# A change to a kernel

A Trainium2 kernel in raw Bass. Each change is traced through the code before it is run; then its result is given, and at the end why.

## The inputs

The reference program's inputs, by name, type and shape:

~~~text
x: float32 [12500, 128]
src: int32 [200000]
dst: int32 [200000]
edge_weight: float32 [200000]
L0_gnn_W: float32 [1, 128]
L1_gnn_W_n: float32 [4, 128, 64]
L1_gnn_a_src: float32 [4, 64]
L1_gnn_a_dst: float32 [4, 64]
L1_gnn_mlp_W1: float32 [256, 256]
L1_gnn_mlp_b1: float32 [256]
L1_gnn_mlp_W2: float32 [256, 128]
L1_gnn_mlp_b2: float32 [128]
L2_gnn_W: float32 [128, 128]
L2_gnn_b: float32 [128]
L3_gnn_We1: float32 [257, 128]
L3_gnn_be1: float32 [128]
L3_gnn_We2: float32 [128, 128]
L3_gnn_be2: float32 [128]
L3_gnn_Wu1: float32 [256, 128]
L3_gnn_bu1: float32 [128]
L3_gnn_Wu2: float32 [128, 128]
L3_gnn_bu2: float32 [128]
L3_gnn_gamma: float32 [128]
L3_gnn_beta: float32 [128]
~~~

## The kernel

This version passes the check below. Parts that the changes do not touch are left out, as marked.

~~~python
from contextlib import ExitStack
import concourse.bass as bass
from concourse import mybir
F32 = mybir.dt.float32
BF16 = mybir.dt.bfloat16
I32 = mybir.dt.int32
U8 = mybir.dt.uint8
ALU = mybir.AluOpType
ACT = mybir.ActivationFunctionType
AX = mybir.AxisListType
P = 128
N = 12500
F = 128
E = 200000
H = 4
DH = 64
# ... lines 17 to 19 left out
NB = 16
EB = NB * P
B = -(-E // EB)
# ... lines 23 to 25 left out
TILES = -(-E // P)
GR = -(-TILES // 4)
SIZE = [min(4, TILES - 4 * g) for g in range(GR)]
# ... lines 29 to 32 left out
RING = 8
W0, W1, XR = F + 1, H * DH + H + 1, F + 8
GX = 18
assert B <= P and ELAST % P == 64
def one_hot(eng, out, iota, index, weight=None):
    if weight is None:
        return eng.tensor_scalar(out, iota, index, None, ALU.is_equal)
    return eng.tensor_scalar(out, iota, index, weight, ALU.is_equal, ALU.mult)
def prog(nc, a, out, stop=99, debug=False):
# ... lines 42 to 59 left out
    with ExitStack() as top:
        def sb(name, shape, dt=F32, ctx=top):
            return ctx.enter_context(nc.sbuf_tensor(name, shape, dt))
# ... lines 63 to 69 left out
        lr = sb("lr", [P, B, NB], BF16)
        regs = sb("regs", [P, B * NB], I32)
        first = top.enter_context(ExitStack())
        lrf = sb("lrf", [P, B, NB], F32, first)
        wn, vs = sb("wn", [P, H, DH], F32, first), sb("vs", [P, 2 * H], F32, first)
        wb = sb("wb", [P, F], F32, first)
        num = dict(grank=sb("grank", [P, NT], I32, first), gnode=sb("gnode", [P, NT], I32, first), degn=sb("degn", [P, NT], F32, first),
                   rb=sb("rb", [1, NT], I32, first))
        hi = sb("hi", [P, B, NB], F32, first)
        lo = sb("lo", [P, B, NB], F32, first)
        s_g = [top.enter_context(nc.semaphore(f"s_ring{i}")) for i in range(RING)]
        s_in = [top.enter_context(nc.semaphore(f"s_in{i}")) for i in range(3)]
        consts = dict(s_g=s_g, landed=[0] * RING, s_in=s_in, come=[0] * 3, iota=iota, iotap=iotap, ident=ident, ones=ones, eps=eps,
                      idx=idx, lr=lr, regs=regs, lrf=lrf, hi=hi, lo=lo, wb=wb, num=num)
        d = dict(pen=pen_d, rowpen=rowpen_d, lrrow=lrrow_d, wcol=wcol_d, x=t0_d[:, 0:F],
                 deg=deg_d, lrn=lrn_d, t1=t1_d, t2=t2_d, t3=t3_d, xp=xp_d, bd=bd_d)
        with ExitStack() as ctx:
            acc = sb("acc0", [P, 1, RANKS], F32, ctx)
            with nc.psum_tensor("hist", [NT, P], F32) as hist:
                with ExitStack() as ring:
                    rows = sb("rows0", [P, 32, 4, W0], F32, ring)
                    tables = dict(wcol=wcol_d, pen=pen_d, rowpen=rowpen_d, lrrow=lrrow_d, base=base_d, rel=rel_d, qbase=qbase_d,
                                  t0=t0_d, bd=bd_d, xp=xp_d)
# ... lines 93 to 101 stand in the diff
                    return
                node0(nc, sb, acc, wn, vs, consts, a, d)
        first.close()
        if stop <= 2:
            return
        big = sb("big", [P, 2, RANKS])
        edge_soft(nc, sb, H, t1_d, big, None, consts, d)
        if debug:
            dump(nc, big[:, :, :].rearrange("p a r -> p (a r)"), dram("acc1_d", (P, 2 * RANKS), F32))
        if stop <= 3:
            return
        node1(nc, sb, big, dn, dinv, gout, consts, a, d)
        w = {n: sb(f"w_{n}", shape, dt) for n, shape, dt in (
# ... lines 115 to 117 left out
        edge_light(nc, sb, "sum", t2_d, big, dict(consts, dn=dn, w=w, a=a), d)
        node2(nc, sb, big, dinv, w, consts, a, d)
        if stop <= 5:
            return
        edge_light(nc, sb, "mlp", t3_d, big, dict(consts, crow=a["L3_gnn_We1"][2 * F:2 * F + 1, :]), dict(d, dst=bd_d))
        node3(nc, sb, big, gout, w, consts, a, d, out)
def prepare(nc, sb, acc, rows, wn, vs, c, a, d):
    ident, iota, iotap, ones, idx, lr, regs, lrf, hi, lo, wb = (
        c[n] for n in ("ident", "iota", "iotap", "ones", "idx", "lr", "regs", "lrf", "hi", "lo", "wb"))
    full, QT = (B - 1) * EB, NB // 4
    CT, NC = 14, 7
    assert NT == CT * NC and 4 * GX + 4 * CT <= 4 * 32
    flat = rows[:, :, :, :].rearrange("p g t f -> p (g t) f")
    with ExitStack() as ctx:
        def s(name, shape, dt=F32):
            return sb(name, shape, dt, ctx)
        def sem(name):
            return ctx.enter_context(nc.semaphore(name))
# ... lines 136 to 145 left out
        pen = s("pen", [B, NB, P + 1])
# ... lines 147 to 153 left out
        wnT, a2 = s("wnT", [DH, H, F]), s("a2", [DH, 2, H])
# ... lines 155 to 158 left out
        s_iota, s_made, s_idx, s_off, s_tp, s_ev = (sem(n) for n in ("s_iota", "s_made", "s_idx", "s_off", "s_tp", "s_ev"))
        s_src, s_dst, s_w = c["s_in"]
        s_st, s_rb, s_sc, s_wn = (sem(n) for n in ("s_st", "s_rb", "s_sc", "s_wn"))
        PAD, CONST, SRCF, HL, CUM, REST, BASES = range(1, 8)
        s_x, s_xo = [sem(f"s_x{i}") for i in range(4)], [sem(f"s_xo{i}") for i in range(2)]
# ... lines 164 to 177 left out
        def _(e):
            e.iota(ii[:, :], [[1, P]], base=0, channel_multiplier=0).then_inc(s_iota, 1)
            e.iota(ip[:, :], [[1, 1]], base=0, channel_multiplier=1).then_inc(s_iota, 1)
            for g in range(GX):
                b16, q = divmod(g, QT)
                e.wait_ge(s_idx, q + 1)
                for j in range(4):
                    t = 4 * q + j
                    e.indirect_dma_start(rows[:, g, j, 0:F], None, a["x"],
                                         bass.IndirectOffsetOnAxis(ap=idx[:, b16, t:t + 1].bitcast(I32), axis=0)
                                         ).then_inc(c["s_g"][g // 4], 16)
        @block.sync
        def _(e):
# ... lines 191 to 204 left out
            for table, w in ((d["bd"], F), (d["xp"], XR)):
                e.dma_start(table[NP:DRANKS, :].rearrange("(p k) f -> p (k f)", p=P), zero[:, 0:2 * w]).then_inc(s_st, 16)
            e.wait_ge(s_made, CUM)
            e.dma_start(d["pen"].rearrange("(b t) e -> b t e", t=NB), pen[:, :, :]).then_inc(s_st, 16)
            e.wait_ge(s_made, BASES)
            for k in range(2):
                e.dma_start(d["rowpen"][k], rowpen[:, k, :]).then_inc(s_st, 16)
            e.dma_start(d["lrrow"], lrb[:, :]).then_inc(s_st, 16)
            e.wait_ge(s_ev, QT)
            e.dma_start(d["wcol"], wcol[:, :, :].rearrange("p b t -> p (b t)")).then_inc(s_st, 16)
# ... lines 215 to 222 left out
            e.dma_start(d["t0"][(NT - 1) * P:NP, :].rearrange("(t p) f -> p t f", p=P), tail[:, :, :]).then_inc(s_st, 16)
            for i in range(2):
                e.wait_ge(s_xo[i], 16 * len(range(i, NC, 2)))
            e.wait_ge(s_st, 16 * 8)
        @block.scalar
        def _(e):
            e.wait_ge(s_src, 48)
            e.dma_start(wb[:, :], a["L0_gnn_W"][0:1, :].broadcast_to([P, F])).then_inc(s_x[0], 16)
# ... lines 231 to 373 left out
    _, v = nc.values_load_multi_w_load_instructions(ap, engines=(engine,), min_val=0, max_val=most,
                                                    skip_runtime_bounds_check_because="no rank is above N")
    return v
def edge_light(nc, sb, mode, table, acc, c, d):
    mlp = mode == "mlp"
    NR, NS, ND, NW = RING, 4, 4, 2
    PE, DVE, SP = mybir.EngineType.PE, mybir.EngineType.DVE, mybir.EngineType.SP
    NQ = NB // 4
    with ExitStack() as ctx:
        def s(name, shape, dt=F32):
            return sb(f"{name}_{mode}", shape, dt, ctx)
        def ps(name, shape):
            return ctx.enter_context(nc.psum_tensor(f"{name}_{mode}", shape, F32))
        def sem(name):
            return ctx.enter_context(nc.semaphore(f"{name}_{mode}"))
        rows = s("rows", [P, NR, 4, F])
        idx, lr, regs = c["idx"], c["lr"], c["regs"]
        S = s("S", [P, NS, 4, P])
        zb = s("zb", [P, 512], BF16)
        iop = ps("iop", [P, 2, P])
        pn = [ps(f"pn{i}", [P, 512]) for i in range(2)]
        if mlp:
# ... lines 396 to 401 left out
            s_base = sem("s_base")
            s_edge = [sem(f"s_edge{i}") for i in range(NW)]
            s_dw = [sem(f"s_dw{i}") for i in range(ND)]
            s_st, s_ex, s_pre, s_gelu = sem("s_st"), sem("s_ex"), sem("s_pre"), sem("s_gelu")
        else:
# ... lines 407 to 412 left out
            s_w, s_dd, s_p, s_pv = sem("s_w"), sem("s_dd"), sem("s_p"), sem("s_pv")
        s_g, landed = c["s_g"], list(c["landed"])
        s_init, s_S, s_mm, s_add = sem("s_init"), sem("s_S"), sem("s_mm"), sem("s_add")
# ... lines 416 to 421 left out
        def _(e):
# ... lines 423 to 441 left out
            e.dma_start(crowb[:, :], c["crow"].broadcast_to([P, F])).then_inc(s_base, 16)
            e.dma_start(w[:, :, :].rearrange("p b t -> p (b t)"), d["wcol"]).then_inc(s_base, 16)
            for g in range(GR):
                b, q = divmod(g, NQ)
                if q == 0:
                    if b >= NW:
                        e.wait_ge(s_ex, (b - NW + 1) * NQ)
                    e.dma_start(lrb[:, b % NW, :], d["lrrow"][b:b + 1, :].broadcast_to([P, EB])).then_inc(s_edge[b % NW], 16)
                    r0 = load_values(nc, SP, regs[BASE:BASE + 1, b * NB:(b + 1) * NB], N)
                if g >= ND:
                    e.wait_ge(s_ex, g - ND + 1)
# ... lines 453 to 455 left out
        def _(e):
            for g in range(GR):
                if g >= NR:
                    e.wait_ge(s_mm, g - NR + 1)
                b, q = divmod(g, NQ)
                for j in range(SIZE[g]):
                    t = 4 * q + j
                    e.indirect_dma_start(rows[:, g % NR, j, :], None, table,
                                         bass.IndirectOffsetOnAxis(ap=idx[:, b, t:t + 1].bitcast(I32), axis=0)
                                         ).then_inc(s_g[g % NR], 16)
# ... lines 466 to 473 left out
        def _(e):
            e.wait_ge(s_init, 1)
# ... lines 476 to 485 left out
            def expand(g):
                sw, nw = windows(g)
                e.wait_ge(sw, nw)
                if g >= 2:
                    e.wait_ge(s_pre, g - 1)
                e.wait_ge(s_st, g + 1)
                for j in range(SIZE[g]):
                    last = e.matmul(pre[g % 2][:, j, :], ST[:, g % 2, j, :], dw[:, g % ND, j, :], start=True, stop=True)
                last.then_inc(s_ex, 1)
            def place(g, r0):
                if g >= 2:
                    e.wait_ge(s_add, g - 1)
                e.matmul(pn[g % 2][:, :], zb[:, 0:P], zb[:, :], start=True, stop=False)
                e.wait_ge(s_S, g + 1)
                if mlp:
                    e.wait_ge(s_gelu, g + 1)
                else:
                    sg, ng = gathered(g)
                    e.wait_ge(sg, ng)
                for j in range(SIZE[g]):
                    last = e.matmul(pn[g % 2][:, bass.ds(r0[j], P)], rows[:, g % NR, j, :], S[:, g % NS, j, :],
                                    start=False, stop=(j == SIZE[g] - 1))
                last.then_inc(s_mm, 1)
# ... lines 509 to 511 left out
            for i in range(GR + lag):
                g = i - lag
                if mlp and i + 1 < GR:
# ... lines 515 to 522 left out
        def _(e):
            e.tensor_copy(iop[:, 0, :], c["iota"][:, :])
            if mlp:
                e.wait_ge(s_base, 32)
                e.tensor_copy(iop[:, 1, :], crowb[:, :])
            e.memset(zb[:, :], 0.0)
            e.drain().then_inc(s_init, 1)
            if not mlp:
                wt = c["w"]
                e.wait_ge(s_w, 16 * 14)
                e.tensor_copy(be9[:, :], be2[:, :].broadcast_to([P, 9]))
# ... lines 534 to 541 left out
                for i in range(3):
                    e.tensor_scalar(mask[:, 3 + i:4 + i], p9, float(i), None, ALU.is_equal)
# ... lines 544 to 578 left out
            def spread(g):
# ... lines 580 to 582 left out
                if g >= 2:
                    e.wait_ge(s_ex, g - 1)
                n = SIZE[g]
                one_hot(e, ST[:, g % 2, 0:n, :].rearrange("p t e -> p (t e)"),
                        lrb[:, b % NW, 4 * q * P:(4 * q + n) * P], c["iotap"][:, 0:1]).then_inc(s_st, 1)
            def hot(g):
                b, q = divmod(g, NQ)
                if g >= NS:
                    e.wait_ge(s_mm, g - NS + 1)
                n = SIZE[g]
                e.tensor_tensor(S[:, g % NS, 0:n, :], iop[:, 0, :].unsqueeze(1).broadcast_to([P, n, P]),
                                lr[:, b, 4 * q:4 * q + n].unsqueeze(2).broadcast_to([P, n, P]),
                                ALU.is_equal).then_inc(s_S, 1)
            def finish(g):
                sg, ng = gathered(g)
                e.wait_ge(sg, ng)
                b, q = divmod(g, NQ)
                for j in range(SIZE[g]):
                    t = 4 * q + j
                    e.scalar_tensor_tensor(rows[:, g % NR, j, :], iop[:, 1, :], w[:, b, t:t + 1], rows[:, g % NR, j, :],
                                           ALU.mult, ALU.add)
                e.wait_ge(s_ex, g + 1)
                e.drain()
                v = rows[:, g % NR, 0:SIZE[g], :]
                e.tensor_tensor(v, v, pre[g % 2][:, 0:SIZE[g], :], ALU.add).then_inc(s_pre, 1)
            def add(g, r0):
                e.drain()
                e.wait_ge(s_mm, g + 1)
                w = acc[:, 1, bass.ds(r0, 4 * P)]
                e.tensor_tensor(w, w, pn[g % 2][:, :], ALU.add).then_inc(s_add, 1)
# ... lines 613 to 617 left out
            for i in range(GR + lag):
                if i + 1 < GR:
                    hot(i + 1)
                if mlp and i < GR:
                    finish(i)
                if mlp and i + 2 < GR:
                    spread(i + 2)
                g = i - lag
                if g < 0:
                    continue
                if g % 16 == 0:
                    most = min(16, GR - g)
                    r0 = load_values(nc, DVE, regs[QB:QB + 1, g:g + most], N)
                add(g, r0[g % 16])
            e.drain()
    for g in range(GR):
        c["landed"][g % NR] += 16 * SIZE[g]
CHAIN = ("score", "scoreT", "scan1", "row1", "scanI", "col1", "scan2", "row2", "scanJ", "col2", "scan3", "exp",
# ... lines 636 to 642 stand in the diff
    first = [sum(sizes[:b]) for b in range(NBAT)]
    batch = [b for b in range(NBAT) for _ in range(sizes[b])]
    assert len(batch) == GR
    blocks = 2 if gat else 1
    wid = H * DH if gat else F
    width = W1 if gat else W0
    NR, NS, LB = 2 * GB, 2 if gat else 4, 8
    AHEAD = NR - 2
    STEPS = 6
    count = [TB if gat else min(4 * n, TILES - 4 * f) for f, n in zip(first, sizes)]
    fetched = [min(4 * n, TILES - 4 * f) for f, n in zip(first, sizes)]
    PE, DVE, SP = mybir.EngineType.PE, mybir.EngineType.DVE, mybir.EngineType.SP
    ident, ones, idx, lr, regs = c["ident"], c["ones"], c["idx"], c["lr"] if heads > 1 else c["lrf"], c["regs"]
    with ExitStack() as ctx:
        def s(name, shape, dt=F32):
            return sb(f"{name}_h{heads}", shape, dt, ctx)
        def ps(name, shape):
            return ctx.enter_context(nc.psum_tensor(f"{name}_h{heads}", shape, F32))
        def sem(name):
            return ctx.enter_context(nc.semaphore(f"{name}_h{heads}"))
        rows = s("rows", [P, NR, 4, width]) if gat else c["rows"]
        early = 0 if gat else GX
        S = s("S", [P, NS, 4, P])
        zb = s("zb", [P, 512], BF16)
        pen = s("pen", [P, 2, P + 1])
        cap = s("cap", [P, P + 1])
        sc = s("sc", [P, TB, heads])
        f, g1, wr = s("f", [P, P]), s("g1", [P, P]), s("wr", [P, P])
        col = s("col", [P, 1])
        alpha = s("alpha", [P, blocks])
        wc = s("wc", [P, 2, TB * heads])
        al = s("al", [1, heads])
        line = s("line", [1, TB * heads])
        class Line:
            def __init__(self, n):
                k = n + 1
# ... lines 679 to 691 stand in the diff
        scT, rp, cp, ap = small[:, 0:P], small[0:1, P:2 * P], small[:, 2 * P:2 * P + 1], small[:, 2 * P + 8:2 * P + 8 + blocks]
        wp = ps("wp", [P, 2, TB * heads])
        if gat:
            lrb = s("lrb", [P, 2, LB * P], U8)
            dw = s("dw", [P, 2, TB, 3 * H // 2])
# ... lines 697 to 708 stand in the diff
            nump = ps("np", [P, 512])
# ... lines 710 to 716 stand in the diff
        def signal(b):
            return c["s_g"][b - NBAT] if NBAT - b < len(last_sizes) else s_gb[b % 2]
        def landed(b):
            if NBAT - b < len(last_sizes):
                return signal(b), c["landed"][b - NBAT] + 16 * fetched[b]
            own = [fetched[k] if gat else max(0, fetched[k] - max(0, 4 * GX - 4 * first[k])) for k in range(b % 2, b + 1, 2)]
            return signal(b), 16 * sum(own)
        def stages(i):
            b = 0 if i < 0 else batch[i] + 1 if i < GR else NBAT
            if b == NBAT:
                return []
            span = min(STEPS, sizes[b - 1] if b else STEPS)
            k = i - (first[b] - span)
            return [(b, step) for step in range(k * STEPS // span, (k + 1) * STEPS // span)] if k >= 0 else []
        def counted(i):
            return [] if gat or i < 0 else [g for g in ((2 * i, 2 * i + 1) if i < HEAD else (i + HEAD,)) if g < GR]
        @block.sync
        def _(e):
            for b in range(NBAT):
                n, have, t0 = count[b], fetched[b], 4 * first[b]
                if gat:
                    for k in range(0, have, LB):
                        m = (t0 + k) // LB
                        many = min(LB, have - k)
                        if m >= 2:
                            e.wait_ge(s_st, (m - 1) * LB // 4)
                        e.dma_start(lrb[:, m % 2, :], d["lrrow"].rearrange("(o b) e -> o (b e)", o=1)[:, m * LB * P:(m + 1) * LB * P]
                                    .broadcast_to([P, LB * P])).then_inc(s_lrb[m % 2], 16)
                        if k == 0 and b >= 2:
                            e.wait_ge(s_ex, first[b - 1])
# ... lines 747 to 749 left out
                if b >= 2:
                    e.wait_ge(s_chain, at(b - 2, "norm"))
                for h in range(heads):
                    e.dma_start(pen[h:n * heads:heads, b % 2, :], d["pen"][t0:t0 + n, :]).then_inc(s_pen[b % 2], 16)
                if b == 0 or n < TB:
                    e.wait_ge(s_init, 1)
                for k in range(2):
                    for h in range(heads):
# ... lines 758 to 760 left out
            if hist is not None:
# ... lines 762 to 765 left out
        def _(e):
            for g in range(early, GR):
                if g >= NR:
                    e.wait_ge(s_mm, g - NR + 1)
                for j in range(SIZE[g]):
                    b16, t = divmod(4 * g + j, NB)
                    e.indirect_dma_start(rows[:, g % NR, j, :], None, table,
                                         bass.IndirectOffsetOnAxis(ap=idx[:, b16, t:t + 1].bitcast(I32), axis=0)
                                         ).then_inc(signal(batch[g]), 16)
        @block.scalar
        def _(e):
            def caps(b):
                R, L = count[b] * heads, lines[b]
                e.wait_ge(s_pen[b % 2], 16 * 3 * heads * (b // 2 + 1))
                if b > 0:
                    e.wait_ge(s_chain, at(b - 1, "norm"))
                e.activation(cap[0:R, :], pen[0:R, b % 2, :], ACT.Relu)
                e.activation(L.cap[:, :], row_pen(b)[:, 0, :, :].rearrange("o h k -> o (h k)"), ACT.Relu)
            def exps(b):
                R = count[b] * heads
                e.wait_ge(s_chain, at(b, "scan3"))
                e.activation(al[:, :], al[:, :], ACT.Exp)
                e.activation(wr[0:R, :], wr[0:R, :], ACT.Exp)
                e.drain().then_inc(s_chain, 1)
            def weights(b):
                R = count[b] * heads
                e.wait_ge(s_chain, at(b, "wT"))
                e.copy(wc[:, b % 2, 0:R], wp[:, b % 2, 0:R])
                e.drain().then_inc(s_chain, 1)
            def scale(g):
# ... lines 796 to 805 stand in the diff
                for b, step in stages(i):
                    if step == 0:
                        caps(b)
                    if step == 0 and b == 0 and not gat:
                        e.wait_ge(s_init, 1)
                        for k in range(0, RANKS, 512):
                            n = min(512, RANKS - k)
                            last = e.copy(acc[:, 0, k:k + n], zb[:, 0:n])
                        last.then_inc(s_zero, 1)
                    if step == 2:
# ... lines 816 to 822 stand in the diff
            e.wait_ge(s_init, 1)
            if hist is not None:
                e.matmul(hist[:, :], zb[:, 0:NT], zb[:, 0:P], start=True, stop=False)
            def turn(b, after, out, x):
                e.wait_ge(s_chain, at(b, after))
                n = x.shape[0]
                e.transpose(out, x, ident[0:n, 0:n]).then_inc(s_chain, 1)
            def chain_mid(b, step):
                n = count[b] * heads
                entries = lines[b].I[:, 0:n] if not gat else line[:, 0:n]
                later = lines[b].J[:, 1:n + 1] if not gat else line[:, 0:n]
                if step == 0:
                    turn(b, "score", scT[0:n, :], sc[:, :, :].rearrange("p t h -> p (t h)")[:, 0:n])
# ... lines 836 to 839 left out
                if step == 3:
                    turn(b, "sum1", rp[:, 0:n], f[0:n, P - 1:P])
                if step == 4:
                    turn(b, "sum2", rp[:, 0:n], g1[0:n, 0:1])
                if step == 5:
                    turn(b, "norm", wp[:, b % 2, 0:n], wr[0:n, :])
            def chain_end(b, step):
                n = count[b] * heads
                if step == 0:
                    turn(b, "scan1", rp[:, 0:n], f[0:n, P - 1:P])
                if step == 1:
                    turn(b, "scan2", rp[:, 0:n], g1[0:n, 0:1])
                if step == 3:
                    turn(b, "scanT", cp[0:n, :], lines[b].T[:, 0:n] if not gat else line[:, 0:n])
                if step == 4:
                    e.wait_ge(s_chain, at(b, "scanK"))
                    if not gat:
                        e.matmul(ap, ones[0:1, :], al[:, :], start=True, stop=True)
                    else:
                        for k in range(2):
                            e.matmul(ap[k * DH:(k + 1) * DH, :], ones[0:1, 0:DH], al[:, k:heads:2], start=True, stop=True)
                    turn(b, "scanK", cp[0:n, :], lines[b].J[:, 1:n + 1] if not gat else line[:, 0:n])
            def expand(g):
                b = batch[g]
                if g == first[b] and b > 0:
                    e.wait_ge(s_chain, at(b - 1, "score"))
                m = 4 * g // LB
                if 4 * g % LB == 0:
                    e.wait_ge(s_dw[m % 4], 16 * sum(min(LB, TILES - k * LB) for k in range(m % 4, m + 1, 4)))
                e.wait_ge(s_st, g + 1)
                for j in range(SIZE[g]):
                    t = 4 * (g - first[b]) + j
                    last = e.matmul(ex[:, t, :, :].rearrange("p k h -> p (k h)"), ST[:, g % 2, j, :], dw[:, b % 2, t, :].bitcast(BF16),
                                    start=True, stop=True)
                last.then_inc(s_ex, 1)
            def clear(g):
                if g >= 2:
                    e.wait_ge(s_add, g - 1)
# ... lines 878 to 885 stand in the diff
                for k in range(blocks):
                    last = e.matmul(pn[g % 2][:, k, bass.ds(r0, P)], rows[:, g % NR, j, k * P:(k + 1) * P],
                                    S[:, g % NS, j, :], start=False, stop=last_tile)
                if last_tile:
                    last.then_inc(s_mm, 1)
            def tally(g):
                e.wait_ge(s_ho, g + 1)
                for j in range(SIZE[g]):
                    last = e.matmul(hist[:, :], ho[:, g % 2, j, :], lo[:, g % 2, j, :], start=False, stop=False)
                last.then_inc(s_hm, 1)
            def number():
                e.matmul(hist[:, :], zb[:, 0:NT], zb[:, 0:P], start=False, stop=True).then_inc(s_hm, 1)
                e.wait_ge(s_num, 1)
# ... lines 899 to 903 left out
                for k, t in enumerate((cnt, pos, node)):
                    last = e.transpose(nump[:, P + 8 + k * NT:P + 8 + (k + 1) * NT], t[:, :], ident[0:NT, 0:NT])
                last.then_inc(s_off, 1)
            for i in range(-AHEAD if gat else -STEPS, GR):
# ... lines 908 to 910 left out
                if i >= 0:
# ... lines 912 to 915 left out
                    for j in range(min(2, SIZE[i])):
                        place(i, j, r0[4 * (i % 4) + j])
                for k, (b, step) in enumerate(todo):
# ... lines 919 to 921 left out
                if i >= 0:
                    for j in range(2, SIZE[i]):
                        place(i, j, r0[4 * (i % 4) + j])
                for b, step in todo[-1:]:
                    chain_end(b, step)
                if hist is not None and i == NUMBER:
                    number()
                if gat and i + AHEAD < GR:
                    expand(i + AHEAD)
        @block.vector
        def _(e):
            e.tensor_copy(iop[:, :], c["iota"][:, :])
            e.memset(zb[:, :], 0.0)
            if gat:
# ... lines 936 to 942 stand in the diff
            e.drain().then_inc(s_init, 1)
            def from_row(L, x, i, n):
                return e.tensor_copy(L.part(x, i, i + n), rp[:, 0:n * heads].rearrange("o (t h) -> o h t", h=heads))
            def to_line(L, x, i, n, last):
                if not gat:
                    return last
                e.drain()
                return e.tensor_copy(line[:, 0:n * heads].rearrange("o (t h) -> o h t", h=heads), L.part(x, i, i + n))
            def forward(L, out, x, bound, start, op):
                return e.tensor_tensor_scan(out[:, :], bound, x[:, :], start, ALU.min, op)
            def backward(L, b, out, x):
                return e.tensor_tensor_scan(out[:, ::-1], row_pen(b)[:, 1, :, :].rearrange("o h k -> o (h k)")[:, ::-1],
                                            x[:, ::-1], -BIG, ALU.min, ALU.max)
            def scan_back(b, out, x, start):
                n = count[b] * heads
                return e.tensor_tensor_scan(out[0:n, ::-1], pen[0:n, b % 2, P:0:-1], x[0:n, ::-1], start, ALU.min, ALU.max)
            def chain_first(b, step):
                n, L = count[b], lines[b]
                old, k0 = lines[b - 1], count[b - 1]
                m = n * heads
                if step == 0:
                    sg, ng = landed(b)
                    if ng > 0:
                        e.wait_ge(sg, ng)
                    if not gat and b == GX // GB and GX % GB:
                        e.wait_ge(c["s_g"][GX // 4], 16 * 4 * (GX % 4))
                        x = rows[:, GB:GX, :, :].rearrange("p g t f -> p (g t) f")
                        n0 = 4 * (GX - GB)
                        e.tensor_tensor(xw[:, 0:n0, :], x[:, :, 0:F], c["wb"][:, :].unsqueeze(1).broadcast_to([P, n0, F]), ALU.mult)
                        e.drain()
                        e.tensor_reduce(x[:, :, F:F + 1], xw[:, 0:n0, :], AX.X, ALU.add)
# ... lines 974 to 984 stand in the diff
                                      .rearrange("p (g t) -> p g t", t=4), rows[:, u:u + ng, :, W1 - 1])
                        e.wait_ge(s_ex, first[b] + sizes[b])
                        e.tensor_reduce(sc[:, 0:4 * ng, :], ex[:, 0:4 * ng, :, :].rearrange("p t k h -> p t h k"), AX.X, ALU.add)
                        e.drain()
                        e.tensor_tensor(sv, sv, sw, ALU.add)
                        e.drain()
                        e.scalar_tensor_tensor(sv, sv, 0.2, sv, ALU.mult, ALU.max).then_inc(s_chain, 1)
                if step == 1:
                    e.wait_ge(s_chain, at(b, "row1"))
                    if b == 0:
                        e.tensor_copy(L.part(L.R, 0, 1), L.part(L.I, L.k - 1, L.k))
                    else:
                        e.tensor_copy(L.part(L.R, 0, 1), old.part(old.I, k0, k0 + 1))
                    from_row(L, L.R, 1, n)
                    e.drain()
                    last = forward(L, L.I, L.R, row_pen(b)[:, 0, :, :].rearrange("o h k -> o (h k)"), -BIG, ALU.max)
                    to_line(L, L.I, 0, n, last).then_inc(s_chain, 1)
                if step == 2:
                    e.wait_ge(s_chain, at(b, "row2"))
                    from_row(L, L.RB, 0, n)
                    e.drain()
                    backward(L, b, L.J, L.RB)
                    e.drain()
                    e.tensor_tensor(al[:, :], L.part(L.R, 0, 1).rearrange("o h k -> o (h k)"),
                                    L.part(L.J, 0, 1).rearrange("o h k -> o (h k)"), ALU.subtract)
                    e.drain()
                    last = e.tensor_scalar(al[:, :], al[:, :], 0.0, None, ALU.min)
                    to_line(L, L.J, 1, n, last).then_inc(s_chain, 1)
                if step == 3:
                    e.wait_ge(s_chain, at(b, "exp"))
                    e.tensor_tensor_scan(f[0:m, :], cap[0:m, 0:P], wr[0:m, :], 0.0, ALU.min, ALU.add).then_inc(s_chain, 1)
                if step == 4:
                    e.wait_ge(s_chain, at(b, "col3"))
# ... lines 1018 to 1021 left out
                    scan_back(b, g1, f, -BIG).then_inc(s_chain, 1)
                if step == 5:
                    e.wait_ge(s_chain, at(b, "col4"))
# ... lines 1025 to 1031 left out
                    e.tensor_tensor(wr[0:m, :], wr[0:m, :], g1[0:m, :], ALU.mult).then_inc(s_chain, 1)
            def chain_second(b, step):
                n, L = count[b], lines[b]
                old, k0 = lines[b - 1], count[b - 1]
                m = n * heads
                if step == 0:
                    e.wait_ge(s_pen[b % 2], 16 * 3 * heads * (b // 2 + 1))
                    e.wait_ge(s_chain, at(b, "scoreT"))
                    e.tensor_tensor_scan(f[0:m, :], pen[0:m, b % 2, 0:P], scT[0:m, :], -BIG, ALU.min, ALU.max
                                         ).then_inc(s_chain, 1)
                if step == 1:
                    e.wait_ge(s_chain, at(b, "col1"))
                    e.tensor_copy(col[0:m, :], cp[0:m, :])
                    e.drain()
                    e.tensor_tensor_scan(f[0:m, :], pen[0:m, b % 2, 0:P], scT[0:m, :], col[0:m, 0:1], ALU.min, ALU.max)
                    e.drain()
                    scan_back(b, g1, f, -BIG).then_inc(s_chain, 1)
                if step == 2:
                    e.wait_ge(s_chain, at(b, "col2"))
# ... lines 1051 to 1054 left out
                    e.tensor_tensor(wr[0:m, :], scT[0:m, :], g1[0:m, :], ALU.subtract).then_inc(s_chain, 1)
                if step == 3:
                    e.wait_ge(s_chain, at(b, "row3"))
                    before = L.part(L.T, L.k - 1, L.k) if b == 0 else old.part(old.T, k0, k0 + 1)
                    e.tensor_tensor(L.part(L.R, 0, 1).rearrange("o h k -> o (h k)"), before.rearrange("o h k -> o (h k)"),
                                    al[:, :], ALU.mult)
                    from_row(L, L.R, 1, n)
                    e.drain()
                    last = forward(L, L.T, L.R, L.cap[:, :], 0.0, ALU.add)
                    if gat:
                        to_line(L, L.T, 0, n, last).then_inc(s_chain, 1)
                    else:
                        last.then_inc(s_chain, 1)
                if step == 4:
                    e.wait_ge(s_chain, at(b, "row4"))
                    from_row(L, L.RB, 0, n)
                    e.drain()
                    backward(L, b, L.J, L.RB)
                    e.drain()
                    e.reciprocal(al[:, :], L.part(L.J, 0, 1).rearrange("o h k -> o (h k)"))
                    e.drain()
                    last = e.tensor_tensor(al[:, :], al[:, :], L.part(L.R, 0, 1).rearrange("o h k -> o (h k)"), ALU.mult)
                    to_line(L, L.J, 1, n, last).then_inc(s_chain, 1)
            def hot(g):
                if g >= NS:
# ... lines 1080 to 1097 stand in the diff
                if g >= 2:
                    e.wait_ge(s_hm, g - 1)
                e.tensor_tensor(ho[:, g % 2, 0:n, :], iop[:, 0:NT].unsqueeze(1).broadcast_to([P, n, NT]),
                                c["hi"][:, b16, t:t + n].unsqueeze(2).broadcast_to([P, n, NT]), ALU.is_equal)
                e.tensor_tensor(lo[:, g % 2, 0:n, :], iop[:, :].unsqueeze(1).broadcast_to([P, n, P]),
                                c["lo"][:, b16, t:t + n].unsqueeze(2).broadcast_to([P, n, P]), ALU.is_equal).then_inc(s_ho, 1)
            def number():
                n = c["num"]
                e.tensor_scalar(ntri[:, :], c["iota"][0:NT, :], c["iotap"][0:NT, 0:1], None, ALU.is_gt)
                e.tensor_scalar(node[:, :], c["iotap"][0:NT, 0:1].broadcast_to([NT, P]), float(P), None, ALU.mult)
                e.wait_ge(s_hm, GR + 1)
                e.tensor_copy(cnt[:, :], hist[:, :])
                e.drain()
# ... lines 1111 to 1137 left out
                for k, x in enumerate(("degn", "grank", "gnode")):
                    e.tensor_copy(n[x][:, :], nump[:, P + 8 + k * NT:P + 8 + (k + 1) * NT])
            def scale(g):
                b = batch[g]
                if g == first[b]:
                    e.wait_ge(s_chain, at(b, "wc"))
                j = SIZE[g] - 1
                t = 4 * (g - first[b]) + j
                v = rows[:, g % NR, j, 0:H * DH].rearrange("p (h d) -> p h d", h=H)
                w = wp[:, b % 2, t * heads:(t + 1) * heads].unsqueeze(2).broadcast_to([P, H, DH])
                e.tensor_tensor(v, v, w, ALU.mult).then_inc(s_scv, 1)
            def spread(g):
# ... lines 1150 to 1152 left out
                if g >= 2:
                    e.wait_ge(s_ex, g - 1)
                n = SIZE[g]
                k = 4 * g % LB * P
                one_hot(e, ST[:, g % 2, 0:n, :].rearrange("p t e -> p (t e)"), lrb[:, m % 2, k:k + n * P],
                        c["iotap"][:, 0:1]).then_inc(s_st, 1)
            def add(g, r0):
                e.drain()
                e.wait_ge(s_mm, g + 1)
                if g == 0 and not gat:
                    e.wait_ge(s_zero, 1)
                if g == first[batch[g]]:
                    v = acc[:, :, bass.ds(r0, 1)]
                    e.tensor_tensor(v, v, alpha[:, :].unsqueeze(2), ALU.mult)
                    e.drain()
                w = acc[:, :, bass.ds(r0, 4 * P)]
                e.tensor_tensor(w, w, pn[g % 2][:, :, :], ALU.add).then_inc(s_add, 1)
            if gat:
                spread(0)
            for i in range(-AHEAD if gat else -STEPS, GR + 1):
                todo = stages(i)
                if i >= 1:
                    g = i - 1
                    if g % 16 == 0:
                        r0 = load_values(nc, DVE, regs[QB:QB + 1, g:min(g + 16, GR)], N)
# ... lines 1178 to 1183 left out
                if gat and 0 <= i + 1 < GR:
# ... lines 1185 to 1187 left out
                if not gat and 0 <= i + 1 < GR:
# ... lines 1189 to 1191 left out
                if hist is not None and i == NUMBER:
                    number()
                if gat and 0 <= i + 1 < GR:
                    scale(i + 1)
                if gat and 0 <= i + 1 + AHEAD < GR:
# ... lines 1197 to 1206 left out
        last = e.bn_aggr(mv[:, j, :], st[:, j, :])
# ... lines 1208 to 1212 left out
def node0(nc, sb, acc, wn, vs, c, a, d):
    ACTE = mybir.EngineType.Activation
    ident = c["ident"]
    with ExitStack() as ctx:
        def s(name, shape, dt=F32):
            return sb(f"n0_{name}", shape, dt, ctx)
        def ps(name, shape):
            return ctx.enter_context(nc.psum_tensor(f"n0_{name}", shape, F32))
        def sem(name):
            return ctx.enter_context(nc.semaphore(f"n0_{name}"))
# ... lines 1223 to 1226 left out
        lr = [s(f"lr{i}", [P, 4 * P], BF16) for i in range(3)]
# ... lines 1228 to 1237 left out
        s_o = [sem(f"s_o{i}") for i in range(2)]
        s_sc = [sem(f"s_sc{i}") for i in range(NX)]
        s_win, s_A, s_Ar, s_Es, s_E, s_y, s_dev, s_rs, s_n, s_T, s_xT, s_H, s_sd, s_tab, s_row = (
            sem(n) for n in ("s_win", "s_A", "s_Ar", "s_Es", "s_E", "s_y", "s_dev", "s_rs", "s_n", "s_T", "s_xT", "s_H", "s_sd", "s_tab", "s_row"))
# ... lines 1242 to 1245 left out
        def load_lr(e, u):
            t, n = unit(u)
            e.dma_start(lr[u % 3][:, 0:n * P], d["lrn"].rearrange("(o t) p -> o (t p)", o=1)[:, t * P:(t + n) * P]
                        .broadcast_to([P, n * P])).then_inc(s_in[u % 3], 16)
# ... lines 1250 to 1270 left out
        def _(e):
# ... lines 1272 to 1277 left out
            for i in range(NX):
                e.wait_ge(s_sc[i], 16 * sum(unit(u)[1] for u in range(i, UNITS, NX)))
# ... lines 1280 to 1326 left out
        def _(e):
# ... lines 1328 to 1340 left out
            def normal(u):
                n = unit(u)[1]
                e.wait_ge(s_rs, u + 1)
                if u >= NX:
                    e.wait_ge(s_sc[u % NX], 16 * sum(unit(k)[1] for k in range(u % NX, u, NX)))
# ... lines 1346 to 1433 left out
def node1(nc, sb, big, dn, dinv, gout, c, a, d):
    ident = c["ident"]
    with ExitStack() as ctx:
        def s(name, shape, dt=F32):
            return sb(f"n1_{name}", shape, dt, ctx)
        def ps(name, shape):
            return ctx.enter_context(nc.psum_tensor(f"n1_{name}", shape, F32))
        def sem(name):
            return ctx.enter_context(nc.semaphore(f"n1_{name}"))
# ... lines 1443 to 1455 left out
        s_w, s_w2, s_dn, s_sq = sem("s_w"), sem("s_w2"), sem("s_dn"), sem("s_sq")
        s_in, come = c["s_in"], list(c["come"])
        s_o = [sem(f"s_o{i}") for i in range(2)]
        s_cc, s_H, s_hid, s_O, s_y, s_dev, s_rs, s_n, s_T, s_self, s_t2 = (
            sem(n) for n in ("s_cc", "s_H", "s_hid", "s_O", "s_y", "s_dev", "s_rs", "s_n", "s_T", "s_self", "s_t2"))
# ... lines 1461 to 1466 left out
        def _(e):
# ... lines 1468 to 1472 left out
            e.dma_start(b2[:, :], a["L1_gnn_mlp_b2"].rearrange("(o f) -> o f", o=1).broadcast_to([P, F])).then_inc(s_w2, 16)
# ... lines 1474 to 1574 left out
        def _(e):
# ... lines 1576 to 1598 left out
            def weigh(u):
# ... lines 1600 to 1604 left out
                e.tensor_tensor(t2[u % 2][:, 0:n, :], big[:, 0, t * P:(t + n) * P].rearrange("p (t f) -> p t f", f=F),
                                dinv[:, t:t + n].unsqueeze(2).broadcast_to([P, n, F]), ALU.mult).then_inc(s_t2, 1)
# ... lines 1607 to 1621 left out
def node2(nc, sb, big, dinv, w, c, a, d):
    ident = c["ident"]
    with ExitStack() as ctx:
        def s(name, shape, dt=F32):
            return sb(f"n2_{name}", shape, dt, ctx)
        def ps(name, shape):
            return ctx.enter_context(nc.psum_tensor(f"n2_{name}", shape, F32))
        def sem(name):
            return ctx.enter_context(nc.semaphore(f"n2_{name}"))
# ... lines 1631 to 1637 left out
        s_o = [sem(f"s_o{i}") for i in range(2)]
        s_A, s_z, s_zg, s_y, s_rs, s_n, s_T, s_xT, s_G, s_ta, s_tb = (
            sem(n) for n in ("s_A", "s_z", "s_zg", "s_y", "s_rs", "s_n", "s_T", "s_xT", "s_G", "s_ta", "s_tb"))
# ... lines 1641 to 1799 left out
def node3(nc, sb, big, gout, w, c, a, d, out):
    ident = c["ident"]
    with ExitStack() as ctx:
        def s(name, shape, dt=F32):
            return sb(f"n3_{name}", shape, dt, ctx)
        def ps(name, shape):
            return ctx.enter_context(nc.psum_tensor(f"n3_{name}", shape, F32))
        def sem(name):
            return ctx.enter_context(nc.semaphore(f"n3_{name}"))
# ... lines 1809 to 1816 left out
        s_o = [sem(f"s_o{i}") for i in range(4)]
        s_T, s_xT, s_U, s_uT, s_O, s_y, s_dev, s_rs, s_n, s_z, s_dez, s_rz, s_res = (
            sem(n) for n in ("s_T", "s_xT", "s_U", "s_uT", "s_O", "s_y", "s_dev", "s_rs", "s_n", "s_z", "s_dez", "s_rz",
# ... lines 1820 to 1837 left out
        def _(e):
# ... lines 1839 to 1845 left out
            for i in range(4):
                e.wait_ge(s_o[i], 16 * sum(unit(u)[1] for u in range(UNITS) if u % 12 // 3 == i))
# ... lines 1848 to 1977 left out
def kernel(**inputs):
# ... lines 1979 to 1990 left out
    at = np.ascontiguousarray(np.transpose(np.stack([np.asarray(inputs["L1_gnn_a_src"]),
# ... lines 1992 to 1998 left out
~~~

## The check

Each version is built for the chip and then run in the instruction-level simulator with its race detector on. The run must end, and the outputs must be finite and agree with the reference within bounds. A version can fail by a data race, a semaphore race, a deadlock, NaN or inf, wrong values, a read of memory that it has not written, or a refusal by the build. The simulator fills memory that was never written with NaN and refuses most reads of bytes that still belong to an earlier tile.

## Change 1, to the kernel above

~~~diff
--- before.py
+++ after.py
@@ -93,9 +93,11 @@
                     prepare(nc, sb, acc, rows, wn, vs, consts, a, tables)
                     if stop <= 0:
                         return
+                    for i, n in enumerate((16, 16, 16, 16, 8)):
+                        consts["landed"][i] += 16 * n
                     edge_soft(nc, sb, 1, t0_d, acc, hist, dict(consts, rows=rows), d)
-                    for i, n in enumerate((16, 16, 16, 16, 8, 24, 16, 11)):
-                        consts["landed"][i] += 16 * n
+                    for i, n in enumerate((32, 32, 20, 20, 19)):
+                        consts["landed"][i + 3] += 16 * n
                 if debug:
                     dump(nc, acc[:, :, :].rearrange("p a r -> p (a r)"), dram("acc0_d", (P, RANKS), F32))
                 if stop <= 1:
@@ -636,7 +638,7 @@
          "sum1", "row3", "scanT", "col3", "sum2", "row4", "scanK", "col4", "norm", "wT", "wc")
 def edge_soft(nc, sb, heads, table, acc, hist, c, d):
     gat = heads > 1
-    GB, last_sizes = (8, [7]) if gat else (16, [10, 6, 4, 3])
+    GB, last_sizes = (8, [7]) if gat else (16, [8, 8, 8, 5, 5, 5])
     TB = 4 * GB
     sizes = [GB] * ((GR - sum(last_sizes)) // GB) + last_sizes
     NBAT = len(sizes)
@@ -679,13 +681,13 @@
                 self.k = k
                 self.R, self.I, self.RB, self.J, self.T, self.cap = (
                     s(f"{x}{n}", [1, heads * k]) for x in ("R", "I", "RB", "J", "T", "cr"))
-                self.pen = [s(f"rp{n}_{i}", [1, 2, heads, k]) for i in range(2 if n == TB else 1)]
+                self.pen = [s(f"rp{n}_{i}", [1, 2, heads, k]) for i in range(2)]
             def part(self, x, i, j):
                 return x[:, :].rearrange("o (h k) -> o h k", h=heads)[:, :, i:j]
-        whole = Line(TB)
-        lines = [whole if n == TB else Line(n) for n in count]
+        sized = {n: Line(n) for n in sorted(set(count), reverse=True)}
+        whole, lines = sized[TB], [sized[n] for n in count]
         def row_pen(b):
-            return lines[b].pen[b % len(lines[b].pen)]
+            return lines[b].pen[b % 2]
         pn = [ps(f"pn{i}", [P, blocks, 512]) for i in range(2)]
         iop = ps("iop", [P, P])
         small = ps("small", [P, 512])
@@ -697,12 +699,12 @@
             ST = s("ST", [P, 2, 4, P], BF16)
             ex = ps("ex", [P, TB, 3, H])
             s_lrb, s_dw = [sem(f"s_lrb{i}") for i in range(2)], [sem(f"s_dw{i}") for i in range(4)]
-            s_st, s_ex, s_sca, s_scv = sem("s_st"), sem("s_ex"), sem("s_sca"), sem("s_scv")
+            s_st, s_ex, s_scv = sem("s_st"), sem("s_ex"), sem("s_scv")
         else:
             ho, lo = s("ho", [P, 2, 4, NT], BF16), s("lo1", [P, 2, 4, P], BF16)
             xw = s("xw", [P, 4 * (GX - GB), F])
             s_zero = sem("s_zero")
-            HEAD, NUMBER = 24, GR - sum(last_sizes)
+            HEAD, NUMBER = 44, GR - sum(last_sizes)
             cnt, ne, cum, local, pos, away, node, ntri = (s(n, [NT, P]) for n in
                                                           ("cnt", "ne", "cum", "local", "pos", "away", "node", "ntri"))
             lrh, off = s("lrh", [NT, P], BF16), s("off", [NT, 2])
@@ -710,7 +712,7 @@
             s_ho, s_hm, s_num, s_off, s_lrn = (sem(n) for n in ("s_ho", "s_hm", "s_num", "s_off", "s_lrn"))
         s_gb = [sem(f"s_gb{i}") for i in range(2)]
         s_pen = [sem(f"s_pen{i}") for i in range(2)]
-        s_init, s_chain, s_S, s_mm, s_add = sem("s_init"), sem("s_chain"), sem("s_S"), sem("s_mm"), sem("s_add")
+        s_init, s_chain, s_S, s_sca, s_mm, s_add = (sem(n) for n in ("s_init", "s_chain", "s_S", "s_sca", "s_mm", "s_add"))
         block = ctx.enter_context(nc.Block())
         def at(b, name):
             return b * len(CHAIN) + CHAIN.index(name) + 1
@@ -796,10 +798,10 @@
                 b = batch[g]
                 if g == first[b]:
                     e.wait_ge(s_chain, at(b, "wc"))
-                for j in range(SIZE[g] - 1):
+                for j in range(SIZE[g] - 1 if gat else SIZE[g]):
                     t = 4 * (g - first[b]) + j
                     for h in range(heads):
-                        v = rows[:, g % NR, j, h * DH:(h + 1) * DH]
+                        v = rows[:, g % NR, j, h * DH:(h + 1) * DH] if gat else rows[:, g % NR, j, 0:F]
                         last = e.activation(v, v, ACT.Copy, scale=wc[:, b % 2, t * heads + h:t * heads + h + 1])
                 last.then_inc(s_sca, 1)
             for i in range(-STEPS, GR):
@@ -816,7 +818,7 @@
                         exps(b)
                     if step == 5:
                         weights(b)
-                if gat and 0 <= i + 1 < GR:
+                if 0 <= i + 1 < GR:
                     scale(i + 1)
         @block.tensor
         def _(e):
@@ -878,8 +880,8 @@
                 for k in range(blocks):
                     e.matmul(pn[g % 2][:, k, :], zb[:, 0:P], zb[:, :], start=True, stop=False)
                 e.wait_ge(s_S, g + 1)
+                e.wait_ge(s_sca, g + 1)
                 if gat:
-                    e.wait_ge(s_sca, g + 1)
                     e.wait_ge(s_scv, g + 1)
             def place(g, j, r0):
                 last_tile = j == SIZE[g] - 1
@@ -936,7 +938,7 @@
                 e.memset(acc[:, :, :], 0.0)
             e.memset(whole.I[:, :], -BIG)
             e.memset(whole.T[:, :], 0.0)
-            for L in [whole] + [x for x in lines if x is not whole]:
+            for L in sized.values():
                 e.memset(L.RB[:, :], -BIG)
                 for t in L.pen:
                     e.memset(t[:, :, :, :], -BIG)
@@ -974,11 +976,14 @@
                         e.drain()
                     ng = -(-fetched[b] // 4)
                     u = first[b] % NR
-                    assert u + ng <= NR
-                    sw = rows[:, u:u + ng, :, wid:wid + heads]
+                    assert not gat or u + ng <= NR
+                    sw = rows[:, u:min(NR, u + ng), :, wid:wid + heads]
                     sv = sc[:, 0:4 * ng, :].rearrange("p (g t) h -> p g t h", t=4)
                     if not gat:
-                        e.tensor_copy(sv, sw).then_inc(s_chain, 1)
+                        last = e.tensor_copy(sv[:, 0:min(ng, NR - u)], sw)
+                        if u + ng > NR:
+                            last = e.tensor_copy(sv[:, NR - u:ng], rows[:, 0:u + ng - NR, :, wid:wid + heads])
+                        last.then_inc(s_chain, 1)
                     else:
                         at0 = 4 * first[b]
                         e.tensor_copy(idx[:, :, :].rearrange("p b t -> p (b t)")[:, at0:at0 + 4 * ng].bitcast(I32)
@@ -1080,18 +1085,9 @@
                     e.wait_ge(s_mm, g - NS + 1)
                 n = SIZE[g]
                 b16, t = divmod(4 * g, NB)
-                if gat:
-                    e.tensor_tensor(S[:, g % NS, 0:n, :], iop[:, :].unsqueeze(1).broadcast_to([P, n, P]),
-                                    lr[:, b16, t:t + n].unsqueeze(2).broadcast_to([P, n, P]),
-                                    ALU.is_equal).then_inc(s_S, 1)
-                    return
-                b = batch[g]
-                if g == first[b]:
-                    e.wait_ge(s_chain, at(b, "wc"))
-                for j in range(n):
-                    k = 4 * (g - first[b]) + j
-                    last = one_hot(e, S[:, g % NS, j, :], iop[:, :], lr[:, b16, t + j:t + j + 1], wc[:, b % 2, k:k + 1])
-                last.then_inc(s_S, 1)
+                e.tensor_tensor(S[:, g % NS, 0:n, :], iop[:, :].unsqueeze(1).broadcast_to([P, n, P]),
+                                lr[:, b16, t:t + n].unsqueeze(2).broadcast_to([P, n, P]),
+                                ALU.is_equal).then_inc(s_S, 1)
             def halves(g):
                 n = SIZE[g]
                 b16, t = divmod(4 * g, NB)
~~~

### Trace

1. Hunks in order.
 - Caller: `landed` gets (16,16,16,16,8)·16 before `edge_soft`, and (32,32,20,20,19)·16 at indices 3..7 after it.
 - `last_sizes` becomes `[8, 8, 8, 5, 5, 5]` for one head.
 - `Line` always has two `pen` buffers; lines are shared by count through `sized`; `row_pen` uses `b % 2`.
 - `HEAD` becomes 44; `s_sca` exists for both modes.
 - ACT `scale` now runs for one head too, on `rows[..., 0:F]`.
 - PE `clear` waits `s_sca` in both modes.
 - The memset loop runs over `sized.values()`.
 - The score copy wraps around the ring.
 - DVE `hot` loses the weighted form and its wait on `at(b, "wc")`.

2. Geometry. TILES = 1563, GR = 391, SIZE[390] = 3. The tail sums to 39, and (391-39)/16 = 22, so NBAT = 28. `first` for batches 22..27 is 352, 360, 368, 376, 381, 386. `count` is 32, 32, 32, 20, 20, 19. `len(batch) == GR` holds.

3. Do the gather semaphores still agree? `NBAT - b < 6` picks b = 23..27 on s_g[3..7]. Batch 23 waits for 256+512 on s_g[3], batch 24 for 128+512 on s_g[4], and the others for 320, 320, 304. The early gathers gave s_g[3] 16 tiles and s_g[4] 8 tiles, so the bases are right because the addition now precedes the call. The wait of 128 on s_g[4] at b = 1 comes long before gather 368, which is behind `s_mm` ≥ 337. The final additions match the fetched counts. For gat, `NBAT - b < 1` never holds, so the list is not read there. This closes.

4. Can shared lines be overwritten early? Batches 22, 23, 24 use Line(32) with pen[0], pen[1], pen[0]. The DMA for 24 waits `at(b - 2, "norm")`, which is 22's norm. `L.cap` is rewritten only after `at(b - 1, "norm")`. `L.R` takes `old.I[k0]` before `forward` rewrites I, with a drain between, just as `whole` has always been shared. The last entry of RB is memset for each of the four lines. Initial pen writes by DMA wait `s_init` for b = 0 or n < TB. The fill shape in lines 758 to 760 is not shown.

5. Space: old floats were 65·10 + (41+25+17+12)·8 = 1410; new ones are (65+33+21+20)·10 = 1390. There are fewer tensors too, so nothing grows there. One semaphore is added.

6. Tallies: i = 0..43 cover groups 0..87, then i = 44 gives 88, up to i = 346 giving 390. `NUMBER` = 391-39 = 352, after the last tally. At i = 352 the next batch is 23 and k = 352-354 = -2, so no chain step stands between PE's and DVE's `number()`. This closes.

7. Wrapped score copy. Batch 26: u = 381 % 32 = 29, ng = 5. The first copy reads slots 29..31 into sv[0:3], the second slots 0..1 into sv[3:5]. Groups 384 and 385 are indeed in slots 0 and 1. Batch 27: u = 2, ng = 5; the twentieth tile is group 358's old column, written earlier and outside `count` = 19. Shapes agree.

8. ACT scaling in place. `v` is 128 fp32 of the row; the scale is a [P,1] fp32 SBUF pointer, legal for ACT. Column F, the score, is not touched. Did the rows land? `wc` of b follows `score` of b, which waits `landed(b)`. Groups 16 and 17 have their xw product in batch 1's score step, before that batch's `wc`. A gather into the slot waits `s_mm`, which follows PE's read, which follows `s_sca`. Last trip: i = 389 scales group 390 with three tiles; i = 390 is excluded by `i + 1 < GR`. `wc` is now written and read by ACT only for one head, with a drain and a wait between.

9. Deadlock? PE at i needs `scale(i)`, issued by ACT at i-1 after `stages(i-1)`, whose PE part is in PE's iteration i-1. At i = first[b]-1, `weights(b)` needs `wT`, which PE issues after placing two tiles of group i, already scaled at i-2. No cycle appears.

10. `hot` now: iop is the sole PSUM tensor input, lr is `lrf` in SBUF, S is fp32. Legal, and the weight moves from S to the row, so the product is the same.

11. The removed block also took `e.wait_ge(s_chain, at(b, "wc"))` from DVE. In gat, DVE's own `scale` still waits for it; for one head no printed DVE line does. What then orders ACT's `e.drain().then_inc(s_chain, 1)` in `weights(b)` before DVE's score increment of b+1, on the same counter?
 - Size 16: stage 0 of b+1 runs at i = first[b]+10. `add` of an earlier group of b waits `s_mm`, which follows `s_sca`, which follows `wc`. Ordered.
 - Size 8, b = 23: stage 0 at i = 362 = first+2; `add(360)` or `add(361)` has been waited for. Ordered.
 - Size 5, b = 25: span = min(6, 5) = 5, so stage 0 of 26 runs at i = 376 = first[25].

12. The last case by hand. At i = 375 DVE gives norm of 25, PE gives `wT`, and ACT waits `wT`, copies, drains and raises `wc`, value V = `at(25, "wc")`. DVE at i = 376 has `add(375)`, which waits `s_mm` ≥ 376. Group 375 belongs to batch 24, so its matmuls wait for `scale(375)`, not for `wc` of 25. PE issues `wT` before the last tiles of 375, so DVE is ordered after `wT` and no further. `landed(26)` needs gathers up to 385, held only by `s_mm` ≥ 354. `hot(376)` waits `s_mm` ≥ 373. Then the score copies of 26 raise `s_chain`.

13. So after V-1, ACT's drain (`wc` of 25) and DVE's copy (`score` of 26) can come in either order. ACT's `scale(376)` waits for V, which either one can bring. With these sizes the old `hot(376)` at i = 375 would have held DVE until `wc`. Batch 26 to 27 repeats it: stage 0 of 27 at i = 381 = first[26]. Does any other wait suffer? PE's `turn(26, "score", ...)` needs V+1, hence both increments, so values are probably unharmed. ACT's own drain stands before its wait, so the ambiguity does no visible damage.

14. Could the omitted lines 1178 to 1191 restore the order? They are not shown. PE's `clear(376)` cannot come before `wT` of 25, since it needs `scale(376)`, which follows `wc`; so the route through `add(375)` cannot carry it.

15. Weighing. Counts, wrap, lines, space, tallies and operands close. The single open fault is the lost DVE wait on `wc`, met at the size-5 batches: two unordered increments of `s_chain` from ACT and DVE, and a wait at V that either can meet. The forecast is a semaphore race near group 376, with some chance that the detector accepts it because ACT's own drain precedes the wait.

Verdict before the run: it fails with a semaphore race (chance of passing: 30 in 100).

### Result

The version passed the check. It also gave the right result on a Trainium2 chip.

## Why change 1 passed

A near version deadlocked:

~~~text
DeadlockException: Deadlock detected!
simulate(): machine quiescent with 36 timeline(s) still parked — deadlock:
  core 0 I-21401: parked on SemWait { wait: SyncWait { sync_type: semaphore, id: 130, ant_name: Some("s_num_h1"), wait_mode: sem_ge_imm, wait_value: Some(1), wait_reg: None }, receive_overhead_ns: 29 }
  core 0 I-29236: parked on SemWait { wait: SyncWait { sync_type: semaphore, id: 129, ant_name: Some("s_hm_h1"), wait_mode: sem_ge_imm, wait_value: Some(392), wait_reg: None }, receive_overhead_ns: 7 }
[cut]
~~~

From that version to this one:

~~~diff
--- before.py
+++ after.py
@@ -97,6 +97,6 @@
                         consts["landed"][i] += 16 * n
                     edge_soft(nc, sb, 1, t0_d, acc, hist, dict(consts, rows=rows), d)
-                    for i, n in enumerate((32, 32, 32, 20, 20, 19)):
-                        consts["landed"][i + 2] += 16 * n
+                    for i, n in enumerate((32, 32, 20, 20, 19)):
+                        consts["landed"][i + 3] += 16 * n
                 if debug:
                     dump(nc, acc[:, :, :].rearrange("p a r -> p (a r)"), dram("acc0_d", (P, RANKS), F32))
@@ -705,5 +705,5 @@
             xw = s("xw", [P, 4 * (GX - GB), F])
             s_zero = sem("s_zero")
-            HEAD, NUMBER = 36, GR - sum(last_sizes)
+            HEAD, NUMBER = 44, GR - sum(last_sizes)
             cnt, ne, cum, local, pos, away, node, ntri = (s(n, [NT, P]) for n in
                                                           ("cnt", "ne", "cum", "local", "pos", "away", "node", "ntri"))
~~~

The easiest place to break is the histogram hand-off. The longer `last_sizes` moves `NUMBER = GR - sum(last_sizes)` from 368 to 352. At that index PE's `number()` raises `s_hm` once and waits for `s_num`, while DVE's `number()` waits for `s_hm` at `GR + 1` = 392, meaning all 391 tallies plus that one.

`counted(i)` gives group `i + HEAD`, so group 390 comes at i = 390 - HEAD. With 44 that is 346, safely earlier. With 36 it is 354, after both engines have entered `number()`, and i = 352 reaches only group 388. PE then waits for DVE, and DVE for tallies that PE has yet to issue. The message shows this pair: `s_num_h1` at 1 and `s_hm_h1` at 392. It names no engines; the code does. The exact offset at the calls is in lines left out. By the formula alone, HEAD must be at least 38.

The rule comes from the code and the message: every increment that a wait counts must be issued before the engines block on each other.

The other differing line added 16 * 32 = 512 to `landed[2]`, although `NBAT - b < len(last_sizes)` puts only batches 23 to 27 on `s_g[3]` to `s_g[7]`. A later wait on `s_g[2]` would likely ask too much; not run.

The trace in hindsight. Step 15 went wrong. The trace saw that `weights(25)`'s `e.drain().then_inc(s_chain, 1)` and DVE's score increment of 26 lack a printed order, and took that for a failure. Step 13 named ACT's `scale` as a waiter at `at(b, "wc")`, but step 15 gave that too little weight. With one head, in the printed lines, only ACT's `scale` waits there, behind ACT's own `e.copy(wc[:, b % 2, 0:R], ...)` and drain. The PSUM page says a drain waits for the engine to go fully idle, so the weights are written whichever increment brings the value. PE's `turn(b, "score", ...)` waits one higher and needs both increments. Step 13 wrote most of this down, and step 15 still forecast a race. The detector did not report this order.

Step 6 did close the histogram risk, with correct numbers, but never named the deadlock it prevents. Step 9 has a slip: with i = first[b]-1, group i is scaled in ACT's iteration i-1, not i-2.

To carry over. When a batch split moves the point where two engines wait for each other, recount that every increment the wait expects is issued before it. When a wait is dropped from a shared counter, list the waiters left at that value before forecasting a race.
